# A change to a kernel

A Trainium2 kernel in raw Bass. Each change is traced through the code before it is run; then its result is given, and at the end why.

## The inputs

From the reference program:

~~~python
kernel_name = 'mk_gnn_resnorm_d4_gnn_r8_f2c5f4'
~~~

The reference program's inputs, by name, type and shape:

~~~text
x: float32 [12500, 64]
src: int32 [200000]
dst: int32 [200000]
edge_attr_64: float32 [200000, 64]
edge_type_8: int32 [200000]
edge_weight: float32 [200000]
L0_gnn_W_self: float32 [64, 64]
L0_gnn_W_neigh: float32 [64, 64]
L0_gnn_bias: float32 [64]
L1_gnn_W1: float32 [64, 64]
L1_gnn_b1: float32 [64]
L1_gnn_W2: float32 [64, 64]
L1_gnn_b2: float32 [64]
L2_gnn_W: float32 [64, 128]
L2_gnn_b: float32 [64]
L2_gnn_gamma: float32 [64]
L2_gnn_beta: float32 [64]
L3_gnn_W_self: float32 [64, 64]
L3_gnn_b_self: float32 [64]
L3_gnn_W: float32 [8, 64, 64]
L3_gnn_att_src: float32 [8, 64]
L3_gnn_att_dst: float32 [8, 64]
L3_gnn_bias: float32 [8, 64]
~~~

## The kernel

This version passes the check below. Parts that the changes do not touch are left out, as marked.

~~~python
import concourse.bass as bass
from concourse import mybir
from contextlib import ExitStack
N, E, D, R = 12500, 200000, 64, 8
P, S = 125, 8
GE = P * S
G = E // GE
Q = 4
IT = G // Q
W = 128
NW = -(-N // W)
NP = NW * W
FW = 32
BT = 7
NB = NW // BT
BC = BT * W
HB = BC // 2
TAIL = N - (NB - 1) * BC
TAIL_TILES, TAIL_ROWS = TAIL // W, TAIL % W
HROW = 72
T = E // P
SG = 100
# ... lines 23 to 28 left out
def program(nc, x, src_p, dst_p, type_p, weight_p, dst_f, type_f, edge_attr, weights, out):
    f32, i32, i16, bf16 = mybir.dt.float32, mybir.dt.int32, mybir.dt.int16, mybir.dt.bfloat16
    ALU, ACT, AX = mybir.AluOpType, mybir.ActivationFunctionType, mybir.AxisListType
    dram = lambda n, s, d=f32: nc.dram_tensor(n, s, d, kind="Internal").ap()
# ... lines 33 to 38 left out
    alpha_d = dram("alpha_d", (E,))
    run_out_d, run_in_d = dram("run_out_d", (2, P, 2 * R + 2)), dram("run_in_d", (2, P, 2 * R))
    with ExitStack() as ctx:
        sb = lambda n, s, d=f32: ctx.enter_context(nc.sbuf_tensor(n, s, d))
        ps = lambda n, s: ctx.enter_context(nc.psum_tensor(n, s, f32))
        sem = lambda n: ctx.enter_context(nc.semaphore(n))
        ident, iota = sb("ident", [128, 128]), sb("iota", [128, W])
        fine_col, node_col = sb("fine_col", [128, NP // FW]), sb("node_col", [128, NW])
        rel_col = sb("rel_col", [128, R])
        wt = {n: sb("w_" + n, list(s)) for n, s in WEIGHTS}
        wn66, wj66 = sb("wn66", [D + 2, D + 2]), sb("wj66", [D + 2, D])
        wd65, wself65 = sb("wd65", [65, D]), sb("wself65", [65, D])
        sdw, brow = sb("sdw", [D, 2 * R]), sb("brow", [1, D])
        eps_col = sb("eps_col", [128, 1])
        idx = sb("idx", [P, Q, S], i32)
        gat = sb("gat", [P, Q, S, HROW])
# ... lines 55 to 69 stand in the diff
        wint = sb("wint", [1, 3, G], i32)
        xs, xd = sb("xs", [128, 2, BT, D]), sb("xd", [128, 2, BT, D + 1])
        stage, xt = sb("stage", [128, 2, BC]), sb("xt", [65, 2, BC])
        ya, yb, yo = sb("ya", [128, BT, D]), sb("yb", [128, BT, D]), sb("yo", [128, 2, BT, D])
        r1, r2 = sb("r1", [128, BT]), sb("r2", [128, BT])
        sd, self_w = sb("sd", [128, BT, 2 * R]), sb("self_w", [128, BT, R])
        bn, bnm = sb("bn", [D, 25, 6]), sb("bnm", [D, 6])
        trip_flat = trip[0:P, :, :, :].rearrange("p g s c -> p (g s c)")
        scan_flat = trip_s[0:P, :, :].rearrange("p t c -> p (t c)")
        dtab3 = trip_s[:, :, :].rearrange("p t c -> p (t c)").bitcast(bf16)[:, 0:NW * 6 * R]\
            .rearrange("p (w c k r) -> p w c k r", w=NW, c=2, k=3)
        src_i, type_i, dst_i = [trip_flat.bitcast(i32)[:, k * T:(k + 1) * T] for k in range(3)]
        dstn_i = scan_flat.bitcast(i32)[:, 0:T]
# ... lines 83 to 90 stand in the diff
        scan_dst_i, scan_type_i = fwd.bitcast(i32), rtype.bitcast(i32)
        run_row = gat[0:1, :, :, :].rearrange("a q s c -> a (q s c)")[:, 0:P * (2 * R + 2)]\
            .rearrange("a (p c) -> a p c", p=P)
        carry_row = ea[0:1, :, :, :].rearrange("a q s d -> a (q s d)")[:, 0:P * 2 * R].rearrange("a (p c) -> a p c", p=P)
        init_row = oh[0:1, :, :, :].rearrange("a u s w -> a (u s w)")[:, 0:P * 2 * R].rearrange("a (p c) -> a p c", p=P)
        score, gap, self_score, self_gap = trip_s[0:P, :, 0], trip_s[0:P, :, 1], trip_s[0:P, :, 2], off
        oht_tile = oht[:, :].rearrange("n (p s) -> n p s", s=S)
        p_sum, p_tr = ps("p_sum", [128, 2, 512]), ps("p_tr", [128, 2, 512])
        p_a, p_b = ps("p_a", [128, 2, 512]), ps("p_b", [128, 2, 512])
        p_tr_flat = p_tr[:, :, :].rearrange("p a c -> p (a c)")
        s_load = [sem(f"s_load{k}") for k in range(6)]
# ... lines 102 to 106 left out
        s_gat = [sem(f"s_gat{q}") for q in range(Q)]
        s_free = [sem(f"s_free{q}") for q in range(Q)]
        s_ea = [sem(f"s_ea{q}") for q in range(Q)]
        s_hest = [sem(f"s_hest{q}") for q in range(Q)]
        s_held = [sem(f"s_held{q}") for q in range(Q)]
        s_pre, s_msg = sem("s_pre"), sem("s_msg")
        s_oh = [[sem(f"s_oh{n}_{h}") for h in range(2)] for n in range(5)]
        s_agg = [sem(f"s_agg{n}") for n in range(5)]
        s_sum = [sem(f"s_sum{n}") for n in range(5)]
        s_acc, s_scan_copy = sem("s_acc"), sem("s_scan_copy")
# ... lines 117 to 120 left out
        s_ein, s_eout, s_alpha, s_alphad, s_alphal = [sem(n) for n in
                                                      ("s_ein", "s_eout", "s_alpha", "s_alphad", "s_alphal")]
        NS = 6
        s_tail = sem("s_tail")
        s_xs = [sem(f"s_xs{u}") for u in range(2)]
        s_xfree = [sem(f"s_xfree{n}") for n in range(NS)]
        s_tr = {n: sem(f"s_tr{n}") for n in (0, 1, 2, 4, 5)}
        s_stage = {n: sem(f"s_stage{n}") for n in (0, 1, 2, 4, 5)}
        s_mid = {n: sem(f"s_mid{n}") for n in (1, 2, 3, 5)}
# ... lines 130 to 132 left out
        s_y = {n: sem(f"s_y{n}") for n in (0, 1, 3, 4, 5)}
        s_yst = [sem(f"s_yst{u}") for u in range(2)]
        s_yfree = {n: sem(f"s_yfree{n}") for n in (0, 1, 3, 4, 5)}
        s_table = sem("s_table")
# ... lines 137 to 142 stand in the diff
        block = ctx.enter_context(nc.Block())
        class Chain:
            def __init__(self, eng, s):
                self.eng, self.s, self.n = eng, s, 0
            def start(self):
                self.eng.sem_clear(self.s)
                self.n = 0
            def add(self, ins):
                ins.then_inc(self.s, 1)
                self.n += 1
# ... lines 153 to 157 left out
        def wait_reg(eng, s, v):
            eng.wait_ge(s, v)
            eng.sem_inc(s_turn, 1)
        def group_windows(eng, table, g):
            v = eng.value_load(win[0:1, table, bass.ds(g, 1)], min_val=0, max_val=(NW * G << 16) - 1)
            return eng.snap((v >> 7) & 511), eng.snap((v & 127) + 1), eng.snap(v >> 16)
        def within(v, most):
            return nc.s_assert_within(v, 0, most, skip_runtime_bounds_check_because=(
                "a group's last window holds its largest dst, which is below N"))
        def two_step(eng, first, second):
            def snap(v):
                return v if isinstance(v, int) else eng.snap(v)
            first(0, 0, 0)
            with eng.Fori(0, NI - 1) as it:
                first(it, 1, snap(it * 2 + 1))
                second(it, 0, snap(it * 2))
                first(snap(it + 1), 0, snap(it * 2 + 2))
                second(it, 1, snap(it * 2 + 1))
            first(NI - 1, 1, NB - 1)
            for u in range(2):
                second(NI - 1, u, NB - 2 + u)
        def rows(table, b):
# ... lines 180 to 185 stand in the diff
        Y = {0: x1_d, 1: x2_d, 3: x3_d, 5: out}
        NI = NB // 2
        stored = {0: 0, 1: 1, 3: 2, 4: 3, 5: 4}
        @block.sync
        def _(sp):
# ... lines 191 to 197 stand in the diff
            sp.dma_start(type_i, type_p.rearrange(flat)).then_inc(s_load[4], 16)
            sp.dma_start(dstn_i, dst_f.rearrange("(p t) -> p t", p=P)).then_inc(s_load[5], 16)
            for name, _ in WEIGHTS:
# ... lines 201 to 207 left out
            sp.dma_start(key_d.rearrange(flat), src_i).then_inc(s_keyst, 16)
            sp.dma_start(dst16_d.rearrange("(p t) -> p t", p=P), dst16).then_inc(s_keyst, 16)
            def refill(n, q, it, source):
                wait_reg(sp, s_free[q], it + (2 + IT * n))
                sp.dma_start(idx[:, q, :], source[:, bass.ds(it * Q + (Q + q), 1), :]
                             .rearrange("p a s -> p (a s)")).then_inc(s_idx[q], 16)
            def first_indices(n, source):
                for q in range(Q):
                    sp.wait_ge(s_free[q], IT * n + 1)
                    sp.dma_start(idx[:, q, :], source[:, q, :]).then_inc(s_idx[q], 16)
            def dense_io(n):
                r0 = (NB - 1) * BC
                def load(u, b):
                    sp.dma_start(xs[:, u, :, :], rows(X[n], b)).then_inc(s_xs[u], 16)
                def load_last():
# ... lines 223 to 227 left out
                    sp.dma_start(xs[:, 1, 0:TAIL_TILES, :], x[r0:r0 + TAIL_TILES * W, :]
                                 .rearrange("(t p) d -> p t d", p=W)).then_inc(s_xs[1], 16)
# ... lines 230 to 243 left out
                def turn(it, final):
                    for u in range(2):
# ... lines 246 to 251 left out
                        wait_reg(sp, s_xfree[n], b + 3)
# ... lines 253 to 256 left out
                        if n != 2:
                            wait_reg(sp, s_yst[u], it * 16 + 16 * (1 + NI * stored[n]))
                            sp.sem_inc(s_yfree[n], 1)
                if n:
                    sp.wait_ge(s_xfree[n - 1], NB + 2)
# ... lines 262 to 276 left out
                for u in range(2):
                    sp.wait_ge(s_yst[u], 16 * NI * (1 + stored[n]))
# ... lines 279 to 323 left out
            sp.dma_start(trip_d.rearrange("(g p e) -> p g e", g=G, p=P),
                         trip[0:P, :, :, :].rearrange("p g s c -> p g (s c)")).then_inc(s_tripd, 16)
# ... lines 326 to 335 left out
                             init_row.rearrange("a p c -> a (p c)")).then_inc(s_rund, 16)
                sp.wait_ge(s_rund, 64 * k + 48)
                sp.dma_start(run_in[:, :], run_in_d[k, :, :]).then_inc(s_rund, 16)
# ... lines 339 to 345 stand in the diff
            with sp.Fori(0, IT - 1) as it:
                for q in range(Q):
                    wait_reg(sp, s_free[q], it + (2 + 4 * IT))
                    sp.dma_start(he_slot[q], he_d[bass.ds(it * Q + (Q + q), 1), :, :]
                                 .rearrange("a p e -> (a p) e")).then_inc(s_held[q], 16)
            dense_io(5)
        @block.gpsimd
        def _(pool):
# ... lines 354 to 358 left out
            nc.gpsimd.iota(iota[:, :], pattern=[[1, W]], base=0, channel_multiplier=0, **exact).then_inc(s_const, 1)
# ... lines 360 to 363 left out
            nc.gpsimd.iota(rel_col[:, :], pattern=[[1, R]], base=0, channel_multiplier=0, **exact).then_inc(s_const, 1)
            def gather_pass(n, table, width):
                with pool.Fori(0, IT) as it:
                    for q in range(Q):
                        wait_reg(pool, s_idx[q], it * 16 + 16 * (1 + IT * n))
                        wait_reg(pool, s_free[q], it + (1 + IT * n))
                        for s in range(S):
# ... lines 371 to 373 left out
                            ).then_inc(s_gat[q], 16)
            gather_pass(0, x, D)
            for n, table in ((1, x1_d), (2, x2_d)):
                pool.wait_ge(s_table, n)
                gather_pass(n, table, D)
# ... lines 379 to 394 stand in the diff
                wait_reg(act, s_sqrt_in[n], b * per + (k + 1))
                if k == per - 1:
                    nc.scalar.activation(r2[:, :], r2[:, :], ACT.Sqrt, bias=eps_col[:, 0:1], scale=1.0 / D)\
                        .then_inc(s_sqrt[n], 1)
                else:
                    nc.scalar.activation(r1[:, :], r1[:, :], ACT.Sqrt).then_inc(s_sqrt[n], 1)
            act.wait_ge(s_vconst, 2)
            act.wait_ge(s_sum[0], 1)
# ... lines 403 to 415 left out
            with act.Fori(0, IT) as it:
                for q in range(Q):
                    wait_reg(act, s_pre, it * Q + (q + 1))
                    nc.scalar.activation(msg[:, q % 2, :, 0:D], ea[:, q, :, :], ACT.Relu).then_inc(s_msg, 1)
                    wait_reg(act, s_msg, it * Q + (G + q + 1))
                    act.sem_inc(s_free[q], 1)
            def hidden(it, u, b):
                wait_reg(act, s_mid[1], b + 1)
                for h, bank in ((0, p_a), (1, p_b)):
                    ins = nc.scalar.activation(xt[0:D, u, h * HB:(h + 1) * HB], bank[0:D, u, 0:HB], ACT.Relu,
                                               bias=wt["b1"][:, 0:1])
                ins.then_inc(s_act[1], 1)
# ... lines 428 to 438 left out
            def scale_shift(it, u, b):
                wait_reg(act, s_mid[3], b + 1)
# ... lines 441 to 444 left out
            with act.Fori(0, NI) as it:
                for u in range(2):
# ... lines 447 to 451 left out
                    for t in range(u, BT, 2):
                        m = (BT * u + t) // 2
                        wait_reg(act, s_h[0][0], it * BT + (m + 1))
                        nc.scalar.activation(hst[:, u, t, :, 0:D],
                                             p_a[:, 0, :].rearrange("p (r d) -> p r d", r=R), ACT.Copy)\
                            .then_inc(s_hc[0][0], 1)
                    wait_reg(act, s_hc[0][0], it * BT + (m + 2))
                    act.sem_inc(s_act[4], 1)
            act.wait_ge(s_zero, 2)
            def free_slot(q, it):
                wait_reg(act, s_scan_copy, it * Q + (q + 1))
                wait_reg(act, s_hest[q], it * 16 + 16)
                act.sem_inc(s_free[q], 1)
            with act.Fori(0, IT) as it:
                for q in range(Q):
                    wait_reg(act, s_gat[q], it * 128 + 128 * (1 + 3 * IT))
                    act.dma_start(he_d[bass.ds(it * Q + q, 1), :, :].rearrange("a p e -> (a p) e"),
                                  gat[:, q, :, :].rearrange("p s c -> p (s c)")).then_inc(s_hest[q], 16)
                    nc.scalar.activation(trip[0:P, bass.ds(it * Q + q, 1), :, 0].rearrange("p a s -> p (a s)"),
                                         gat[:, q, :, D], ACT.Copy).then_inc(s_scan_copy, 1)
# ... lines 472 to 474 left out
            act.wait_ge(s_scan_copy, G)
            act.sem_inc(s_trip, 1)
            for k, (dst, srcv) in enumerate(((score, gap), (self_score, self_gap))):
                act.wait_ge(s_ein, k + 1)
                nc.scalar.activation(dst, srcv, ACT.Exp).then_inc(s_eout, 1)
# ... lines 480 to 482 left out
        def _(pe):
            pe.wait_ge(s_const, 2)
            pe.wait_ge(s_cols, 1)
            for c in range(4):
                for a in range(2):
                    at = (c % 2) * G + a * SG
                    ins = nc.tensor.matmul(p_a[0:1, c // 2, at:at + SG], wcols[:, c, a:a + 1], ident[0:SG, 0:SG],
# ... lines 490 to 492 left out
            for r in range(R):
                ins = nc.tensor.matmul(p_b[0:D, 0, 2 * r:2 * r + 2], wt["wrt"][:, r * D:(r + 1) * D],
# ... lines 495 to 498 left out
            def sum_pass(n, width, ready, lhs):
                with pe.Fori(0, IT) as it:
                    for q in range(Q):
                        _, cnt, cum = group_windows(pe, 0, it * Q + q)
                        ready(it, q)
                        with pe.Fori(0, cnt) as k:
                            for s in range(S):
                                if s % (S // 2) == 0:
                                    pe.wait_ge(s_oh[n][s // (S // 2)], cum + k + 1)
                                ins = nc.tensor.matmul(p_sum[0:width, 0, 0:W], lhs(q, s), oh[:, 0, s, :],
                                                       start=(s == 0), stop=(s == S - 1))
                            ins.then_inc(s_agg[n], 1)
            def transposes(n, width, src):
                for t in range(BT):
                    ins = nc.tensor.transpose(p_tr[0:width, t // 4, (t % 4) * W:(t % 4 + 1) * W], src(t), ident[:, :])
# ... lines 514 to 516 left out
            sum_pass(0, D + 2, lambda it, q: wait_reg(pe, s_msg, it * Q + (q + 1)), lambda q, s: msg[:, q % 2, s, 0:D + 2])
            with pe.Fori(0, NI) as it:
                for u in range(2):
                    b = pe.snap(it * 2 + u)
                    wait_reg(pe, s_xs[u], it * 16 + 16 * (1 + NI * 0))
# ... lines 522 to 524 left out
                    wait_reg(pe, s_xfree[0], b + 1)
                    for t in range(BT):
                        nc.tensor.matmul(p_a[:, u, t * D:(t + 1) * D], tile(xt, u, t, D + 1), wt["ws65"][:, :],
                                         start=True, stop=True)
                        ins = nc.tensor.matmul(p_b[:, u, t * 66:(t + 1) * 66], tile(stage, u, t, 66), wn66[:, :],
                                               start=True, stop=True)
                    ins.then_inc(s_mm[0], 1)
            sum_pass(1, D, lambda it, q: wait_reg(pe, s_msg, it * Q + (G + q + 1)), lambda q, s: msg[:, q % 2, s, 0:D])
            def layer1(it, u, b):
                wait_reg(pe, s_xs[u], it * 16 + 16 * (1 + NI * 1))
# ... lines 535 to 537 left out
                wait_reg(pe, s_xfree[1], b + 1)
                for h, bank in ((0, p_a), (1, p_b)):
                    ins = nc.tensor.matmul(bank[0:D, u, 0:HB], wt["w1"][:, :],
                                           stage[0:D, u, h * HB:(h + 1) * HB], start=True, stop=True)
                ins.then_inc(s_mid[1], 1)
            def layer2(it, u, b):
                wait_reg(pe, s_act[1], b + 1)
                for t in range(BT):
                    ins = nc.tensor.matmul(p_a[:, u, t * D:(t + 1) * D], tile(xt, u, t, D + 1),
                                           wt["w2b"][:, :], start=True, stop=True)
                ins.then_inc(s_mm[1], 1)
            two_step(pe, layer1, layer2)
            sum_pass(2, D, lambda it, q: wait_reg(pe, s_gat[q], it * 128 + 128 * (1 + 2 * IT)),
                     lambda q, s: gat[:, q, s, 0:D])
            pe.wait_ge(s_sum[2], 1)
            with pe.Fori(0, NI) as it:
                for u in range(2):
# ... lines 555 to 559 left out
                    wait_reg(pe, s_mid[2], b + 1)
                    for h, bank in ((0, p_a), (1, p_b)):
                        nc.tensor.matmul(bank[0:D, u, 0:HB], wd65[:, :], stage[0:D + 1, u, h * HB:(h + 1) * HB],
                                         start=True, stop=False)
                        ins = nc.tensor.matmul(bank[0:D, u, 0:HB], wj66[:, :], sum_t[0:D + 2, nodes(b, HB, h * HB)],
                                               start=False, stop=True)
                    ins.then_inc(s_mm[2], 1)
            with pe.Fori(0, NI) as it:
                for u in range(2):
                    b = pe.snap(it * 2 + u)
                    wait_reg(pe, s_mid[3], b + 3)
                    wait_reg(pe, s_xfree[3], b + 1)
                    for t in range(BT):
                        ins = nc.tensor.transpose(p_b[:, u, t * D:(t + 1) * D], tile(xt, u, t, D), ident[0:D, 0:D])
                    ins.then_inc(s_mm[3], 1)
            with pe.Fori(0, NI) as it:
                for u in range(2):
                    b = pe.snap(it * 2 + u)
                    wait_reg(pe, s_xs[u], it * 16 + 16 * (1 + NI * 4))
# ... lines 579 to 581 left out
                    wait_reg(pe, s_xfree[4], b + 1)
# ... lines 583 to 585 left out
                    for t in range(BT):
                        k, m = (BT * u + t) % 2, (BT * u + t) // 2
                        wait_reg(pe, s_hc[0][k], it * BT + (m + 1))
                        ins = nc.tensor.matmul(p_a[:, k, :], tile(xt, u, t, D), wt["wcat"][:, :],
                                               start=True, stop=True)
                        ins.then_inc(s_h[0][k], 1)
                    wait_reg(pe, s_h[0][k], it * BT + (m + 1))
                    pe.sem_inc(s_mm[4], 1)
            with pe.Fori(0, IT) as it:
                for q in range(Q):
                    first, cnt, cum = group_windows(pe, 1, it * Q + q)
                    with pe.Fori(0, cnt) as k:
                        wait_reg(pe, s_oh[3][0], cum + k + 1)
                        w = within(first + k, NW - 1)
                        table = dtab3[:, bass.ds(w, 1), :, :, :].rearrange("p a c k r -> p (a c k r)")
                        for s in range(S):
# ... lines 602 to 609 stand in the diff
                    wait_reg(pe, s_xs[u], it * 16 + 16 * (1 + NI * 5))
                    wait_reg(pe, s_stage[5], b + 1)
                    transposes(5, D, lambda t: xs[:, u, t, :])
                    wait_reg(pe, s_stage[5], b + 2)
                    wait_reg(pe, s_xfree[5], b + 1)
                    for t in range(BT):
                        nc.tensor.matmul(p_a[:, u, t * D:(t + 1) * D], tile(xt, u, t, D + 1), wself65[:, :],
                                         start=True, stop=True)
                        ins = nc.tensor.matmul(p_b[:, u, t * HROW:(t + 1) * HROW], tile(stage, u, t, HROW),
                                               ident[0:HROW, 0:HROW], start=True, stop=True)
                    ins.then_inc(s_mid[5], 1)
                    for t in range(BT):
                        k, m = (BT * u + t) % 2, (BT * u + t) // 2
                        wait_reg(pe, s_hc[1][k], it * BT + (m + 1))
                        ins = nc.tensor.matmul(p_sum[:, k, :], tile(xt, u, t, D), wt["wcat"][:, :],
                                               start=True, stop=True)
                        ins.then_inc(s_h[1][k], 1)
                    wait_reg(pe, s_h[1][k], it * BT + (m + 1))
                    pe.sem_inc(s_mm[5], 1)
        @block.vector
# ... lines 630 to 637 stand in the diff
                for s in group:
                    dve.sem_inc(s, credit)
            for s in (s_tr[2], s_mid[2], s_mid[3]):
                dve.sem_inc(s, 2)
            for n in range(2):
                for k in range(2):
                    dve.sem_inc(s_hc[n][k], 1)
# ... lines 645 to 647 left out
            vec.memset(msg[:, :, :, D + 1], 1.0).then_inc(s_vconst, 1)
            vec.memset(xs[:, :, :, :], 0.0).then_inc(s_vconst, 1)
            ch.start()
            dve.wait_ge(s_load[0], 16)
# ... lines 652 to 654 left out
            for table, shift in ((0, 5), (1, 7)):
                lo, steps = ends_i[:, 2, :], ends_i[:, 3, :]
                ch(vec.tensor_single_scalar(lo, ends_i[:, 0, :], shift, op=ALU.arith_shift_right))
                ch(vec.tensor_copy(wcols[:, 2 * table, :], lo))
                ch(vec.scalar_tensor_tensor(out=steps, in0=wcols[:, 2 * table, :], scalar=-float(1 << shift),
                                            in1=ends_g[:, 1, :], op0=ALU.mult, op1=ALU.add))
                ch(vec.tensor_single_scalar(steps, steps, 7, op=ALU.arith_shift_right))
# ... lines 662 to 668 stand in the diff
            for table in range(2):
                first, more, before, upto_g = (wrows[:, 2 * table, :], wrows[:, 2 * table + 1, :],
                                               wrows[:, 4, :], wrows[:, 5, :])
                ch(vec.tensor_scalar_add(upto_g, more, 1.0))
                ch(vec.tensor_tensor_scan(before, wones[:, :], upto_g, 0.0, ALU.mult, ALU.add))
                ch(vec.tensor_tensor(before, before, upto_g, ALU.subtract))
                for c, rowv in enumerate((first, more, before)):
                    ch.add(vec.tensor_copy(wint[:, c, :], rowv))
                ch.wait()
# ... lines 678 to 684 stand in the diff
            ch.add(vec.tensor_copy(wn66[:, :], ident[0:D + 2, 0:D + 2]))
            ch(vec.memset(wj66[:, :], 0.0))
            ch.add(vec.tensor_copy(wj66[0:D, :], wt["wj"][:, :]))
            ch.add(vec.tensor_tensor(wd65[0:D, :], wt["wi"][:, :], wt["wj"][:, :], ALU.subtract))
# ... lines 689 to 692 left out
            dve.wait_ge(s_sdw, 1)
            ch(vec.tensor_copy(sdw[:, :].rearrange("d (c r) -> d c r", c=2),
                               p_b[0:D, 0, 0:2 * R].rearrange("d (r c) -> d c r", c=2)))
# ... lines 696 to 707 stand in the diff
                    half = S // 2
                    for h in range(2):
                        dst = dstf[:, bass.ds(g, 1), h * half:(h + 1) * half].rearrange("p a s -> p (a s)")
                        vec.scalar_tensor_tensor(
                            out=oh[:, 0, h * half:(h + 1) * half, :], in0=bc(dst.unsqueeze(2), P, half, W),
                            scalar=fine_col[0:P, bass.ds(at, 1)], in1=bc(iota[0:P, :].unsqueeze(1), P, half, W),
                            op0=ALU.subtract, op1=ALU.is_equal).then_inc(s_oh[n][h], 1)
# ... lines 715 to 720 stand in the diff
                with dve.Fori(0, IT) as it:
                    for q in range(Q):
                        g = it * Q + q
                        first, cnt, cum = group_windows(dve, 0, g)
                        prepare(it, q, g)
                        sum_windows(n, width, g, first, cnt, cum)
# ... lines 727 to 750 stand in the diff
                ch(vec.tensor_tensor(ya[:, :, :], ya[:, :, :], bc(r2[:, :].unsqueeze(2), 128, BT, D), ALU.subtract))
                ch(vec.tensor_tensor(yb[:, :, :], ya[:, :, :], ya[:, :, :], ALU.mult))
                ch(vec.tensor_reduce(out=r2[:, :], in_=yb[:, :, :], op=ALU.add, axis=AX.X))
                dve.sem_inc(s_sqrt_in[n], 1)
                wait_reg(dve, s_sqrt[n], b * (2 if n == 0 else 1) + (2 if n == 0 else 1))
                ch(vec.reciprocal(r2[:, :], r2[:, :]))
                wait_reg(dve, s_yfree[n], b + 1)
                vec.tensor_tensor(yo[:, u, :, :], ya[:, :, :], bc(r2[:, :].unsqueeze(2), 128, BT, D), ALU.mult)\
                    .then_inc(s_y[n], 1)
                wait_reg(dve, s_y[n], b + 1)
# ... lines 761 to 767 stand in the diff
                    ch.start()
                    wait_reg(dve, s_mm[0], b + 3)
                    own, nb = bank(p_a, u, D), bank(p_b, u, D + 2)
                    ch.add(vec.tensor_copy(deg[:, bass.ds(b * BT, BT)], nb[:, :, D + 1]))
                    ch(vec.tensor_scalar_max(r1[:, :], nb[:, :, D], 1e-8))
# ... lines 773 to 782 left out
                    wait_reg(dve, s_xs[u], it * 16 + 16 * (1 + NI * 0))
                    ch(vec.tensor_tensor(ya[:, :, :], ya[:, :, :], xs[:, u, :, :], ALU.add))
                    dve.sem_inc(s_xfree[0], 1)
                    layer_norm(0, b, u)
            def prepare1(it, q, g):
                wait_reg(dve, s_gat[q], it * 128 + 128 * (1 + IT))
                wait_reg(dve, s_ea[q], it * 16 + 16)
                vec.tensor_tensor(ea[:, q, :, :], ea[:, q, :, :], gat[:, q, :, 0:D], ALU.add).then_inc(s_pre, 1)
# ... lines 791 to 795 left out
            def finish(n, p):
                def residual(it, u, b):
                    ch.start()
                    wait_reg(dve, s_mm[n], b + 3)
                    wait_reg(dve, s_xs[u], it * 16 + 16 * (1 + NI * n))
                    ch(vec.tensor_tensor(ya[:, :, :], bank(p, u, D), xs[:, u, :, :], ALU.add))
                    dve.sem_inc(s_xfree[n], 1)
# ... lines 803 to 807 left out
            sum_pass(2, D, prepare2, lambda q: dve.sem_inc(s_free[q], 1))
            def scale_rows(it, u, b):
                wait_reg(dve, s_xs[u], it * 16 + 16 * (1 + NI * 2))
# ... lines 811 to 816 left out
                dve.sem_inc(s_xfree[2], 1)
            def keep_h(it, u, b):
                wait_reg(dve, s_mm[2], b + 3)
                vec.tensor_copy(sum_t[0:D, nodes(b, HB)], p_a[0:D, u, 0:HB])
                vec.tensor_copy(sum_t[0:D, nodes(b, HB, HB)], p_b[0:D, u, 0:HB]).then_inc(s_mid[2], 1)
            two_step(dve, scale_rows, keep_h)
            dve.wait_ge(s_mid[2], NB + 2)
# ... lines 824 to 835 left out
            def leaky(it, u, b):
                wait_reg(dve, s_act[3], b + 1)
                vec.scalar_tensor_tensor(out=xt[0:D, u, :], in0=stage[0:D, u, :], scalar=0.01,
                                         in1=stage[0:D, u, :], op0=ALU.mult, op1=ALU.max).then_inc(s_mid[3], 1)
            two_step(dve, leaky, finish(3, p_b))
            ch.start()
            dve.wait_ge(s_y[3], NB)
# ... lines 843 to 845 left out
            with dve.Fori(0, NI) as it:
                for u in range(2):
# ... lines 848 to 850 left out
                    for t in range(1 - u, BT, 2):
                        m = (BT * u + t) // 2
                        wait_reg(dve, s_h[0][1], it * BT + (m + 1))
                        vec.tensor_copy(hst[:, u, t, :, 0:D], p_a[:, 1, :].rearrange("p (r d) -> p r d", r=R))\
                            .then_inc(s_hc[0][1], 1)
                    wait_reg(dve, s_mm[4], b + 3)
                    ch(vec.tensor_copy(sd[:, :, :], bank(p_sum, u, 2 * R)))
                    dve.sem_inc(s_xfree[4], 1)
                    table = dtab[:, bass.ds(b * BT, BT), :]
# ... lines 860 to 864 left out
                    wait_reg(dve, s_hc[0][1], it * BT + (m + 2))
# ... lines 866 to 868 left out
            table = dtab[:, :, :].rearrange("p w (c r) -> p w c r", c=2)
# ... lines 870 to 889 left out
            for m_ in masks:
                ch.add(vec.tensor_scalar(m_, m_, 1.0, BIG, ALU.subtract, ALU.mult))
            ch.add(vec.tensor_copy(runs[:, 2 * R:2 * R + 2], ends[:, :]))
            ch.wait()
            with dve.Fori(0, IT) as it:
                for q in range(Q):
# ... lines 896 to 902 stand in the diff
                        w = dve.snap(within(first + k, NW - 1))
                        ch2 = Chain(dve, s_vch)
                        ch2.start()
                        vec.tensor_scalar(oht[:, 0:GE], drow[:, q % 2, :], node_col[:, bass.ds(w, 1)], None,
                                          ALU.is_equal).then_inc(s_oh[3][0], 1)
                        wait_reg(dve, s_agg[3], cum + k + 1)
# ... lines 909 to 915 stand in the diff
                    dve.sem_inc(s_drused, 1)
            dve.sem_inc(s_trip, 1)
            ch.start()
# ... lines 919 to 997 left out
            with dve.Fori(0, R) as r:
# ... lines 999 to 1007 left out
                ch2(vec.scalar_tensor_tensor(out=fwd, in0=rtype, scalar=rel_col[0:P, bass.ds(r, 1)], in1=fwd,
                                             op0=ALU.is_equal, op1=ALU.mult))
                ch2(vec.tensor_tensor(best, best, fwd, ALU.add))
            ch.start()
            ch(vec.reciprocal(best, best))
# ... lines 1013 to 1043 stand in the diff
    from concourse.bass_utils import run_bass_kernel_spmd
    nc = bacc.Bacc("TRN2", target_bir_lowering=False, num_devices=1)
    arrays = {}
    def given(name, a):
# ... lines 1048 to 1072 left out
~~~

## The check

Each version is built for the chip and then run in the instruction-level simulator with its race detector on. The run must end, and the outputs must be finite and agree with the reference within bounds. A version can fail by a data race, a semaphore race, a deadlock, NaN or inf, wrong values, a read of memory that it has not written, or a refusal by the build. The simulator fills memory that was never written with NaN and refuses most reads of bytes that still belong to an earlier tile.

## Change 1, to the kernel above

~~~diff
--- before.py
+++ after.py
@@ -55,15 +55,15 @@
         ea = sb("ea", [P, Q, S, D])
         msg = sb("msg", [P, 2, S, HROW])
         oh = sb("oh", [P, 2, S, W])
-        dstf, edge_w, typef = sb("dstf", [P, G, S]), sb("edge_w", [P, G, S]), sb("typef", [P, G, S])
+        dstf, edge_w, typef = [sb(n, [P, G + 1, S]) for n in ("dstf", "edge_w", "typef")]
         trip, trip_s = sb("trip", [128, G, S, 3]), sb("trip_s", [128, T, 3])
         drow, oht = sb("drow", [128, 2, GE], i16), sb("oht", [128, S * W], bf16)
-        toh, sel, sel2 = sb("toh", [P, S, R]), sb("sel", [P, S, 2, 3 * R]), sb("sel2", [P, S, 2])
+        toh, sel, sel2 = sb("toh", [P, 2, S, R]), sb("sel", [P, S, 2, 3 * R]), sb("sel2", [P, S, 2])
         ends, runs, run_in = sb("ends", [P, 2]), sb("runs", [P, 2 * R + 2]), sb("run_in", [P, 2 * R])
         sum_t = sb("sum_t", [128, NP + W - FW])
         deg = sb("deg", [128, NW])
         dtab = sb("dtab", [128, NW, 2 * R])
-        win = sb("win", [1, 2, G], i32)
+        win = sb("win", [1, 2, G + 1], i32)
         link_row = sb("link_row", [1, 4, P + 1])
         ends_g, ends_i = sb("ends_g", [SG, 2, 2]), sb("ends_i", [SG, 4, 2], i32)
         wcols, wrows, wones = sb("wcols", [SG, 4, 2]), sb("wrows", [1, 6, G]), sb("wones", [1, G])
@@ -83,8 +83,9 @@
         dst16 = scan_flat[:, 2 * T:2 * T + T // 2].bitcast(i16)
         stat_i = oh[0:SG, :, :, :].rearrange("p a s w -> p (a s w)")[:, 0:2 * GE].bitcast(i32)
         stat_i = stat_i.rearrange("p (a e) -> p a e", a=2)
-        self_h = trip[:, :, :, :].rearrange("p g s c -> p (g s c)")[:, 0:BT * R * D]\
-            .rearrange("p (t r d) -> p t r d", t=BT, r=R)
+        self_h = [flat[:, 0:BT * R * D].rearrange("p (t r d) -> p t r d", t=BT, r=R)
+                  for flat in (trip[:, :, :, :].rearrange("p g s c -> p (g s c)"),
+                               trip_s[:, :, :].rearrange("p t c -> p (t c)"))]
         hst = sum_t[:, 0:2 * BT * R * HROW].rearrange("p (u t r c) -> p u t r c", u=2, t=BT, r=R)
         rtype, brk_f, brk_b, lead, trail, val, fwd = [sum_t[0:P, k * T:(k + 1) * T] for k in range(7)]
         bwd, best, off = [trip_flat[:, k * T:(k + 1) * T] for k in range(3)]
@@ -137,6 +138,8 @@
         s_bn, s_bnr, s_bnc = sem("s_bn"), sem("s_bnr"), sem("s_bnc")
         s_h = [[sem(f"s_h{n}_{k}") for k in range(2)] for n in range(2)]
         s_hc = [[sem(f"s_hc{n}_{k}") for k in range(2)] for n in range(2)]
+        s_more = sem("s_more")
+        s_group = sem("s_group")
         s_self, s_selfsum = sem("s_self"), sem("s_selfsum")
         s_vch, s_pch = sem("s_vch"), sem("s_pch")
         s_turn = sem("s_turn")
@@ -180,6 +183,10 @@
             return table[bass.ds(b * BC, BC), :].rearrange("(t p) d -> p t d", p=W)
         def of_group(buf, g):
             return buf[:, bass.ds(g, 1), :].rearrange("p a s -> p (a s)")
+        def bc(ap, *shape):
+            return ap.to_broadcast(list(shape))
+        def by_tile(ap, width):
+            return bc(ap.unsqueeze(2), P, S, width)
         def nodes(b, width=BC, at=0):
             return bass.ds(b * BC + at, width)
         X = [x, x1_d, x2_d, x2_d, x3_d, x3_d]
@@ -191,7 +198,7 @@
             flat = "p g s -> p (g s)"
             sp.dma_start(stat_i, dst_f.rearrange("(a g e) -> g a e", a=2, g=SG)).then_inc(s_load[0], 16)
             sp.dma_start(dst_i, dst_p.rearrange(flat)).then_inc(s_load[1], 16)
-            sp.dma_start(edge_w[:, :, :].rearrange(flat), weight_p.rearrange(flat)).then_inc(s_load[2], 16)
+            sp.dma_start(edge_w[:, 0:G, :].rearrange(flat), weight_p.rearrange(flat)).then_inc(s_load[2], 16)
             for q in range(Q):
                 sp.dma_start(idx[:, q, :], src_p[:, q, :]).then_inc(s_idx[q], 16)
             sp.dma_start(src_i, src_p.rearrange(flat)).then_inc(s_load[3], 16)
@@ -339,7 +346,7 @@
             sp.wait_ge(s_alpha, 1)
             sp.dma_start(alpha_d.rearrange("(p t) -> p t", p=P), val).then_inc(s_alphad, 16)
             sp.wait_ge(s_alphad, 16)
-            sp.dma_start(edge_w[:, :, :], alpha_d.rearrange("(g p s) -> p g s", g=G, p=P)).then_inc(s_alphal, 16)
+            sp.dma_start(edge_w[:, 0:G, :], alpha_d.rearrange("(g p s) -> p g s", g=G, p=P)).then_inc(s_alphal, 16)
             he_slot = [gat[:, q, :, :].rearrange("p s c -> p (s c)") for q in range(Q)]
             for q in range(Q):
                 sp.dma_start(he_slot[q], he_d[q, :, :]).then_inc(s_held[q], 16)
@@ -379,16 +386,30 @@
             pool.wait_ge(s_table, 4)
             pool.wait_ge(s_keyst, 32)
             gather_pass(3, rel_d, HROW)
-            with pool.Fori(0, NB) as b:
-                wait_reg(pool, s_self, b + 1)
-                width = R * D // 2
-                v = self_h[:, :, :, :].rearrange("p t r d -> p t (r d)")
-                for step in range(3):
-                    nc.gpsimd.tensor_tensor(v[:, :, 0:width], v[:, :, 0:width], v[:, :, width:2 * width], ALU.add)\
-                        .then_inc(s_pch, 1)
-                    wait_reg(pool, s_pch, b * 3 + (step + 1))
-                    width //= 2
-                pool.sem_inc(s_selfsum, 1)
+            pool.wait_ge(s_alphal, 16)
+            with pool.Fori(0, IT) as it:
+                for q in range(Q):
+                    g = it * Q + q
+                    alpha = of_group(edge_w, g)
+                    wait_reg(pool, s_group, it * Q + (q + 1))
+                    wait_reg(pool, s_held[q], it * 16 + 16)
+                    nc.gpsimd.tensor_tensor(msg[:, q % 2, :, 0:D], gat[:, q, :, 0:D], by_tile(alpha, D), ALU.mult)
+                    wait_reg(pool, s_oh[4][0], it * Q + (q + 1))
+                    nc.gpsimd.tensor_tensor(msg[:, q % 2, :, D:HROW], toh[:, q % 2, :, :], by_tile(alpha, R), ALU.mult)\
+                        .then_inc(s_msg, 1)
+                    wait_reg(pool, s_msg, it * Q + (2 * G + q + 1))
+                    pool.sem_inc(s_free[q], 1)
+            with pool.Fori(0, NI) as it:
+                for u in range(2):
+                    wait_reg(pool, s_self, it * 2 + (u + 1))
+                    width = R * D // 2
+                    v = self_h[u].rearrange("p t r d -> p t (r d)")
+                    for step in range(3):
+                        nc.gpsimd.tensor_tensor(v[:, :, 0:width], v[:, :, 0:width], v[:, :, width:2 * width], ALU.add)\
+                            .then_inc(s_pch, 1)
+                        wait_reg(pool, s_pch, it * 6 + (u * 3 + step + 1))
+                        width //= 2
+                    pool.sem_inc(s_selfsum, 1)
         @block.scalar
         def _(act):
             def square_root(n, b, k, per):
@@ -602,8 +623,22 @@
                             ins = nc.tensor.matmul(p_sum[:, 0, s * 6 * R:(s + 1) * 6 * R], oht_tile[:, :, s], table,
                                                    start=True, stop=True)
                         ins.then_inc(s_agg[3], 1)
-            sum_pass(4, HROW, lambda it, q: wait_reg(pe, s_msg, it * Q + (2 * G + q + 1)),
-                     lambda q, s: msg[:, q % 2, s, :])
+            with pe.Fori(0, IT) as it:
+                for q in range(Q):
+                    u = q % 2
+                    def window(ready):
+                        for s in range(S):
+                            if s % (S // 2) == 0:
+                                ready(s // (S // 2))
+                            ins = nc.tensor.matmul(p_sum[0:HROW, u, 0:W], msg[:, u, s, :], oh[:, u, s, :],
+                                                   start=(s == 0), stop=(s == S - 1))
+                        ins.then_inc(s_agg[4], 1)
+                    _, cnt, cum = group_windows(pe, 0, it * Q + q)
+                    wait_reg(pe, s_msg, it * Q + (2 * G + q + 1))
+                    window(lambda h: wait_reg(pe, s_oh[4][h], it * Q + (q + 1)))
+                    with pe.If(cnt > 1):
+                        with pe.Fori(1, cnt) as k:
+                            window(lambda h: None if h else wait_reg(pe, s_more, cum + k + 1))
             with pe.Fori(0, NI) as it:
                 for u in range(2):
                     b = pe.snap(it * 2 + u)
@@ -630,8 +665,6 @@
         def _(dve):
             ch = Chain(dve, s_vch)
             vec = nc.vector
-            def bc(ap, *shape):
-                return ap.to_broadcast(list(shape))
             for q in range(Q):
                 dve.sem_inc(s_free[q], 1)
             for group, credit in ((s_xfree, 2), (s_mm, 2), (s_stage.values(), 1), (s_yfree.values(), 2)):
@@ -662,7 +695,9 @@
                 ch(vec.tensor_copy(wcols[:, 2 * table + 1, :], steps))
             dve.sem_inc(s_cols, 1)
             dve.wait_ge(s_load[1], 16)
-            vec.tensor_copy(dstf[:, :, :].rearrange("p g s -> p (g s)"), dst_i)
+            vec.memset(dstf[:, G, :], 0.0)
+            vec.memset(win[:, :, G], 0)
+            vec.tensor_copy(dstf[:, 0:G, :].rearrange("p g s -> p (g s)"), dst_i)
             dve.wait_ge(s_rows, 1)
             ch(vec.tensor_copy(wrows[:, 0:2, :], p_a[0:1, 0, 0:2 * G].rearrange("a (c g) -> a c g", c=2)))
             ch(vec.tensor_copy(wrows[:, 2:4, :], p_a[0:1, 1, 0:2 * G].rearrange("a (c g) -> a c g", c=2)))
@@ -678,7 +713,7 @@
                 ch(vec.tensor_single_scalar(wint[:, 0, :], wint[:, 0, :], 7, op=ALU.logical_shift_left))
                 ch(vec.tensor_single_scalar(wint[:, 2, :], wint[:, 2, :], 16, op=ALU.logical_shift_left))
                 ch(vec.tensor_tensor(wint[:, 0, :], wint[:, 0, :], wint[:, 1, :], ALU.bitwise_or))
-                ch(vec.tensor_tensor(win[:, table, :], wint[:, 0, :], wint[:, 2, :], ALU.bitwise_or))
+                ch(vec.tensor_tensor(win[:, table, 0:G], wint[:, 0, :], wint[:, 2, :], ALU.bitwise_or))
             dve.sem_inc(s_win, 1)
             dve.wait_ge(s_const, 6)
             dve.wait_ge(s_wload, 16 * len(WEIGHTS))
@@ -696,12 +731,11 @@
             dve.wait_ge(s_load[3], 16)
             dve.wait_ge(s_load[4], 16)
             dve.wait_ge(s_load[5], 16)
-            ch.add(vec.tensor_copy(typef[:, :, :].rearrange("p g s -> p (g s)"), type_i))
+            vec.memset(typef[:, G, :], 0.0)
+            ch.add(vec.tensor_copy(typef[:, 0:G, :].rearrange("p g s -> p (g s)"), type_i))
             ch.add(vec.scalar_tensor_tensor(out=src_i, in0=src_i, scalar=float(R), in1=type_i, op0=ALU.mult, op1=ALU.add))
             ch(vec.tensor_copy(dst16, dstn_i))
             dve.sem_inc(s_key, 1)
-            def by_tile(ap, width):
-                return bc(ap.unsqueeze(2), P, S, width)
             def sum_windows(n, width, g, first, cnt, cum):
                 with dve.Fori(0, cnt) as k:
                     at = dve.snap(within(first + k * (W // FW), (N - 1) // FW))
@@ -715,6 +749,46 @@
                     wait_reg(dve, s_agg[n], cum + k + 1)
                     part = sum_t[0:width, bass.ds(at * FW, W)]
                     vec.tensor_tensor(part, part, p_sum[0:width, 0, 0:W], ALU.add).then_inc(s_acc, 1)
+            def piped_pass(width):
+                half = S // 2
+                def one_hot(u, g, at, h, dones):
+                    dst = dstf[:, bass.ds(g, 1), h * half:(h + 1) * half].rearrange("p a s -> p (a s)")
+                    ins = vec.scalar_tensor_tensor(
+                        out=oh[:, u, h * half:(h + 1) * half, :], in0=bc(dst.unsqueeze(2), P, half, W),
+                        scalar=fine_col[0:P, bass.ds(at, 1)], in1=bc(iota[0:P, :].unsqueeze(1), P, half, W),
+                        op0=ALU.subtract, op1=ALU.is_equal)
+                    if dones[h] is not None:
+                        ins.then_inc(dones[h], 1)
+                def add(u, at, done):
+                    wait_reg(dve, s_agg[4], done)
+                    part = sum_t[0:width, bass.ds(at * FW, W)]
+                    vec.tensor_tensor(part, part, p_sum[0:width, u, 0:W], ALU.add).then_inc(s_acc, 1)
+                def first_window(u, g):
+                    at = within(group_windows(dve, 0, g)[0], (N - 1) // FW)
+                    vec.tensor_tensor(toh[:, u, :, :], by_tile(of_group(typef, g), R),
+                                      bc(rel_col[0:P, :].unsqueeze(1), P, S, R), ALU.is_equal)
+                    for h in range(2):
+                        one_hot(u, g, at, h, s_oh[4])
+                for _ in range(2):
+                    dve.sem_inc(s_group, 1)
+                ch.start()
+                ch(vec.memset(sum_t[0:width, :], 0.0))
+                first_window(0, 0)
+                with dve.Fori(0, IT) as it:
+                    for q in range(Q):
+                        g = it * Q + q
+                        first, cnt, cum = group_windows(dve, 0, g)
+                        first_window(1 - q % 2, g + 1)
+                        add(q % 2, within(first, (N - 1) // FW), cum + 1)
+                        dve.sem_inc(s_more, 1)
+                        with dve.If(cnt > 1):
+                            with dve.Fori(1, cnt) as k:
+                                at = dve.snap(within(first + k * (W // FW), (N - 1) // FW))
+                                for h in range(2):
+                                    one_hot(q % 2, g, at, h, (None, s_more))
+                                add(q % 2, at, cum + k + 1)
+                        dve.sem_inc(s_group, 1)
+                vec.memset(r1[:, :], 0.0).then_inc(s_sum[4], 1)
             def sum_pass(n, width, prepare, done=None):
                 ch.start()
                 ch(vec.memset(sum_t[0:max(width, D + 2), :], 0.0))
@@ -727,24 +801,14 @@
                         if done:
                             done(q)
                 vec.memset(r1[:, :], 0.0).then_inc(s_sum[n], 1)
-            def weighted(n):
-                landed, per, base = (s_gat, 16 * S, 0) if n == 0 else (s_held, 16, 0)
-                count = 0 if n == 0 else 2 * G
-                def prepare(it, q, g):
-                    wait_reg(dve, landed[q], it * per + per)
-                    w = of_group(edge_w, g)
-                    if n == 0:
-                        vec.tensor_copy(msg[:, q % 2, :, D], w)
-                    else:
-                        ch.start()
-                        ch(vec.tensor_tensor(toh[:, :, :], by_tile(of_group(typef, g), R),
-                                             bc(rel_col[0:P, :].unsqueeze(1), P, S, R), ALU.is_equal))
-                        vec.tensor_tensor(msg[:, q % 2, :, D:HROW], toh[:, :, :], by_tile(w, R), ALU.mult)
-                    vec.tensor_tensor(msg[:, q % 2, :, 0:D], gat[:, q, :, 0:D], by_tile(w, D), ALU.mult)\
-                        .then_inc(s_msg, 1)
-                    wait_reg(dve, s_msg, it * Q + (count + q + 1))
-                    dve.sem_inc(s_free[q], 1)
-                return prepare
+            def weighted(it, q, g):
+                wait_reg(dve, s_gat[q], it * 16 * S + 16 * S)
+                w = of_group(edge_w, g)
+                vec.tensor_copy(msg[:, q % 2, :, D], w)
+                vec.tensor_tensor(msg[:, q % 2, :, 0:D], gat[:, q, :, 0:D], by_tile(w, D), ALU.mult)\
+                    .then_inc(s_msg, 1)
+                wait_reg(dve, s_msg, it * Q + (q + 1))
+                dve.sem_inc(s_free[q], 1)
             def layer_norm(n, b, u):
                 ch(vec.tensor_reduce(out=r2[:, :], in_=ya[:, :, :], op=ALU.add, axis=AX.X))
                 ch(vec.tensor_scalar(r2[:, :], r2[:, :], 1.0 / D, None, ALU.mult))
@@ -761,7 +825,7 @@
             def bank(p, u, width):
                 return p[:, u, 0:BT * width].rearrange("p (t d) -> p t d", t=BT)
             dve.wait_ge(s_load[2], 16)
-            sum_pass(0, D + 2, weighted(0))
+            sum_pass(0, D + 2, weighted)
             with dve.Fori(0, NI) as it:
                 for u in range(2):
                     b = dve.snap(it * 2 + u)
@@ -896,7 +960,7 @@
                     g = it * Q + q
                     first, cnt, cum = group_windows(dve, 1, g)
                     ch.start()
-                    ch(vec.tensor_tensor(toh[:, :, :], by_tile(of_group(typef, g), R),
+                    ch(vec.tensor_tensor(toh[:, 0, :, :], by_tile(of_group(typef, g), R),
                                          bc(rel_col[0:P, :].unsqueeze(1), P, S, R), ALU.is_equal))
                     wait_reg(dve, s_drow[q % 2], it * 32 + 16 * (1 + q // 2))
                     with dve.Fori(0, cnt) as k:
@@ -909,7 +973,7 @@
                         ch2(vec.tensor_tensor(
                             sel[:, :, :, :].rearrange("p s c (k r) -> p s (c k) r", k=3),
                             p_sum[0:P, 0, 0:S * 6 * R].rearrange("p (s c r) -> p s c r", s=S, c=6),
-                            bc(toh[:, :, :].unsqueeze(2), P, S, 6, R), ALU.mult))
+                            bc(toh[:, 0, :, :].unsqueeze(2), P, S, 6, R), ALU.mult))
                         ch2(vec.tensor_reduce(out=sel2[:, :, :], in_=sel[:, :, :, :], op=ALU.add, axis=AX.X))
                         part = trip[0:P, bass.ds(g, 1), :, 1:3].rearrange("p a s c -> p (a s) c")
                         ch2(vec.tensor_tensor(part, part, sel2[:, :, :], ALU.add))
@@ -1013,31 +1077,33 @@
             ch(vec.tensor_tensor(val, score, best, ALU.mult))
             dve.sem_inc(s_alpha, 1)
             dve.wait_ge(s_alphal, 16)
-            sum_pass(4, HROW, weighted(4))
-            with dve.Fori(0, NI) as it:
-                for u in range(2):
-                    b = dve.snap(it * 2 + u)
-                    ch.start()
-                    wait_reg(dve, s_mid[5], b + 1)
-                    own, nb = bank(p_a, u, D), bank(p_b, u, HROW)
-                    ch(vec.tensor_scalar(self_w[:, :, :], nb[:, :, D:HROW], -1.0, 1.0, ALU.mult, ALU.add))
-                    for t in range(BT):
-                        k, m = (BT * u + t) % 2, (BT * u + t) // 2
-                        wait_reg(dve, s_h[1][k], it * BT + (m + 1))
-                        vec.tensor_tensor(self_h[:, t, :, :], p_sum[:, k, :].rearrange("p (r d) -> p r d", r=R),
-                                          bc(self_w[:, t, :].unsqueeze(2), 128, R, D), ALU.mult)\
-                            .then_inc(s_hc[1][k], 1)
-                    for k in range(2):
-                        m = (BT * u + BT - 1 - (BT * u + BT - 1 + k) % 2) // 2
-                        wait_reg(dve, s_hc[1][k], it * BT + (m + 2))
-                    dve.sem_inc(s_self, 1)
-                    wait_reg(dve, s_xs[u], it * 16 + 16 * (1 + NI * 5))
-                    ch(vec.tensor_tensor(ya[:, :, :], xs[:, u, :, :], own, ALU.add))
-                    ch(vec.tensor_tensor(ya[:, :, :], ya[:, :, :], nb[:, :, 0:D], ALU.add))
-                    dve.sem_inc(s_xfree[5], 1)
-                    wait_reg(dve, s_selfsum, b + 1)
-                    ch(vec.tensor_tensor(ya[:, :, :], ya[:, :, :], self_h[:, :, 0, :], ALU.add))
-                    layer_norm(5, b, u)
+            piped_pass(HROW)
+            def scale_self(it, u, b):
+                ch.start()
+                wait_reg(dve, s_mid[5], b + 1)
+                nb = bank(p_b, u, HROW)
+                ch(vec.tensor_scalar(self_w[:, :, :], nb[:, :, D:HROW], -1.0, 1.0, ALU.mult, ALU.add))
+                for t in range(BT):
+                    k, m = (BT * u + t) % 2, (BT * u + t) // 2
+                    wait_reg(dve, s_h[1][k], it * BT + (m + 1))
+                    vec.tensor_tensor(self_h[u][:, t, :, :], p_sum[:, k, :].rearrange("p (r d) -> p r d", r=R),
+                                      bc(self_w[:, t, :].unsqueeze(2), 128, R, D), ALU.mult)\
+                        .then_inc(s_hc[1][k], 1)
+                for k in range(2):
+                    m = (BT * u + BT - 1 - (BT * u + BT - 1 + k) % 2) // 2
+                    wait_reg(dve, s_hc[1][k], it * BT + (m + 2))
+                dve.sem_inc(s_self, 1)
+            def finish5(it, u, b):
+                ch.start()
+                own, nb = bank(p_a, u, D), bank(p_b, u, HROW)
+                wait_reg(dve, s_xs[u], it * 16 + 16 * (1 + NI * 5))
+                ch(vec.tensor_tensor(ya[:, :, :], xs[:, u, :, :], own, ALU.add))
+                ch(vec.tensor_tensor(ya[:, :, :], ya[:, :, :], nb[:, :, 0:D], ALU.add))
+                dve.sem_inc(s_xfree[5], 1)
+                wait_reg(dve, s_selfsum, b + 1)
+                ch(vec.tensor_tensor(ya[:, :, :], ya[:, :, :], self_h[u][:, :, 0, :], ALU.add))
+                layer_norm(5, b, u)
+            two_step(dve, scale_self, finish5)
 def kernel(**inputs):
     import numpy as np
     import concourse.bacc as bacc
~~~

### Trace

1. The hunks, in order.
- Buffers: `dstf`, `edge_w`, `typef` gain a group G; `toh` gets two slots; `win` gains column G.
- `self_h` becomes two views, on `trip` and `trip_s`.
- Semaphores `s_more`, `s_group`. `bc`, `by_tile` move outward, `of_group` is reused.
- SP: DMAs into `edge_w` name `0:G`.
- Pool: the weighting of pass 4 moves here (`msg`, `gat`, `toh`, `s_held`, `s_free`, `s_msg`); the self sums alternate u.
- PE: pass 4 uses `p_sum` bank u and `oh[:, u]`, waiting on `s_oh[4]` or `s_more`.
- DVE set-up: memsets of the extra rows, `win[:, table, 0:G]`.
- DVE: `piped_pass`; `weighted` reduced to pass 0; `toh[:, 0]` in pass 3; the last dense phase split into `scale_self` and `finish5` under `two_step`.

2. Space and shapes. Growth is 3·32 bytes, 256 bytes for `toh` and 8 for `win`, about 360 bytes: small. A `self_h` view holds 7·8·64 = 3584 floats; `trip` and `trip_s` hold 200·24 = 4800 and 1600·3 = 4800. They fit on 128 partitions.

3. Is the look-ahead past the last group backed by data? At g = 199, `first_window(1 - q % 2, g + 1)` reads group 200. `vec.memset(win[:, :, G], 0)`, `vec.memset(dstf[:, G, :], 0.0)` and `vec.memset(typef[:, G, :], 0.0)` write it, and the later chained instructions are waited for. `at` is 0, within 390. It leaves `s_oh[4]` at 201, which no wait needs. Closed.

4. Pool, group g. It waits `s_group` >= g+1. DVE gives 2 credits and one per finished group, so groups up to g-2 must be finished. Group 0 passes with 2, group 2 needs 3, which group 0 supplies; group 199 needs 200, so 198 finished. Finished means DVE passed `wait_reg(dve, s_agg[4], done)` for that group's windows, so PE has read `msg[:, u]`. `s_held[q]` at `it*16+16` covers `gat`, `s_alphal` covers `edge_w`. The operands are all SBUF, legal for GpSimd. The two products write disjoint columns 0:64 and 64:72, and the second read of `toh` follows `s_oh[4][0]` >= g+1, raised by the one-hot after the `toh` write. Pool waits for its own `s_msg` before `s_free`. Closed.

5. `s_free[q]`: credit 1 plus four passes of IT gives 4·IT+1; after Pool's first increment 4·IT+2, the SP refill's wait at it = 0. At it = 48 the refill asks 4·IT+50, supplied by Pool's 49th. Counts agree. `s_msg` runs 2G+1 up to 3G, with Pool the only incrementer in this pass.

6. `toh` reuse: `first_window(g+1)` overwrites the slot of group g-1. DVE passed `s_agg[4]` for g-1, which PE raised after `s_msg` for g-1, which Pool raised after reading `toh`. Closed. `oh[:, 1-u]` is covered by the same `s_agg` wait.

7. `s_more`: before group g it holds cum. `dve.sem_inc(s_more, 1)` makes cum+1; the second half one-hot of window k makes cum+k+1. PE waits cum+k+1 at half 0. For cum = 5, cnt = 3: 6, 7, 8, and PE asks 7 and 8. Only one window is outstanding, because `add` waits `s_agg` before the next. Closed. Deadlock: `first_window(g+1)` has no wait, so PE and Pool always get their one-hots; closed.

8. PSUM banks: PE group g+1 writes bank 1-u while DVE reads bank u. The last reader of bank 1-u, the add of g-1, was issued before the one-hots of g+1 whose completion PE waits for, and VectorE is a strict FIFO by the Trainium skill's TensorE page. No collision or overwrite.

9. Are successive adds into `sum_t` ordered? `part` is read and written by `vec.tensor_tensor(part, part, p_sum[0:width, u, 0:W], ALU.add).then_inc(s_acc, 1)`. In the old form the order was add(k), one-hots of k+1 raising `s_oh`, PE, `s_agg`, then add(k+1). The wait on `s_agg` therefore proved that an instruction issued after add(k) had completed, and so add(k) too.
New order with cnt = 1: one-hot(1), add(0), one-hot(2), add(1). Add(1) waits for `s_agg` of group 1. PE raises that after `s_oh[4]` at 2, met by one-hot(1), issued before add(0), and after `s_msg` at 2G+2.

10. Does the Pool path carry add(0)? Pool's group 1 needs `s_group` >= 2, met by the two starting credits. In general group g+1 needs the credit of group g-1, and that credit is a bare `dve.sem_inc`, a sequencer instruction, which the Trainium skill's PSUM page says is no completion signal. So add(g) reaches add(g+1) through no semaphore. `s_acc` is raised by the add, but no printed line in the pass waits on it. The completion of one-hot(g+2), which would show add(g) finished, is not awaited by DVE before add(g+1).

11. Do the parts overlap? A group holds 1000 edges, and 200 groups share 12500 nodes, about 62 nodes each, while a part is 128 columns. Neighbouring groups' starts lie about two fine steps of 32 apart, so typical parts share around 64 columns on 72 partitions. The second add reads columns that the first writes.

12. Does queue order close it? The Trainium skill's VectorE page says the DRAIN does not make a same-engine read-after-write safe, and that a semaphore or one intervening DVE op removes the measured staleness. Three ops (`toh` and two one-hots) sit between, so values on the chip would likely be right. A race detector goes by ordering, however. The surrounding code waits after each dependent DVE instruction through `ch(...)`, the memset of `sum_t` included, and the former loop had the transitive wait. Within a group with cnt > 1 the order is held: one-hot(k), issued after add(k-1), raises `s_more` and PE awaits it. The gap is only across a group boundary, 199 times.

13. Dense phase: `two_step` runs scale(0), scale(1), finish(0), scale(2), finish(1). PE block 2 needs `s_xfree[5]` >= 3, given by finish(0), so it advances. `self_w` is reused only after the `s_hc[1]` waits. `self_h[u]` is reused after finish(b) with its chained read. `s_pch` counts 6·it+3·u+step+1, three per block. `s_selfsum` is b+1. Last block 13: `s_pch` ends at 42. First writes into `p_sum` depend on staging lines that are left out. Closed as far as printed.

14. Weighing. Buffer reuse, counts and banks hold. The one open access is the read of `sum_t` by add(g+1) after the write by add(g), with no completion wait between them since the one-hot was hoisted. It is met at groups 0 and 1 on every schedule, and the forecast is a data race report; the residual doubt is whether in-order VectorE execution satisfies the detector.

Verdict before the run: it fails with a data race (chance of passing: 40 in 100).

### Result

The version failed with a data race.

~~~text
RaceCondition: Single-core race (core 0)
READ(sum_t) without proper synchronization with prior op WRITE(sum_t) which is DVE instruction #4885, but this READ is only synchronized with DVE instructions through #4884.
Prior Instruction I-6240 : DVE TensorTensor out=[dt.float32@sum_t_set:R[DVE_tmp_6249][[12640, 72], [1, 128]]] in=[dt.float32@sum_t_set:R[DVE_tmp_6249][[12640, 72], [1, 128]], dt.float32@p_sum_set:[[1024, 72], [1, 128]]] op=AluOpType.add  update:S[s_acc]++1
Current Instruction I-6358 : DVE TensorTensor out=[dt.float32@sum_t_set:R[DVE_tmp_6367][[12640, 72], [1, 128]]] in=[dt.float32@sum_t_set:R[DVE_tmp_6367][[12640, 72], [1, 128]], dt.float32@p_sum_set+512:[[1024, 72], [1, 128]]] op=AluOpType.add  update:S[s_acc]++1
~~~

## Trying a fix

Steps 9 and 10 found this: the add on `p_sum_set+512`, bank 1, reads `sum_t` ordered only through DVE #4884, while the prior group's add, #4885, writes it. The repair must await each add's completion before the next; a fresh count `s_part` does so and keeps the look-ahead.

~~~diff
--- before.py
+++ after.py
@@ -139,5 +139,5 @@
         s_h = [[sem(f"s_h{n}_{k}") for k in range(2)] for n in range(2)]
         s_hc = [[sem(f"s_hc{n}_{k}") for k in range(2)] for n in range(2)]
-        s_more = sem("s_more")
+        s_more, s_part = sem("s_more"), sem("s_part")
         s_group = sem("s_group")
         s_self, s_selfsum = sem("s_self"), sem("s_selfsum")
@@ -760,8 +760,9 @@
                     if dones[h] is not None:
                         ins.then_inc(dones[h], 1)
-                def add(u, at, done):
-                    wait_reg(dve, s_agg[4], done)
+                def add(u, at, before):
+                    wait_reg(dve, s_part, before)
+                    wait_reg(dve, s_agg[4], before + 1)
                     part = sum_t[0:width, bass.ds(at * FW, W)]
-                    vec.tensor_tensor(part, part, p_sum[0:width, u, 0:W], ALU.add).then_inc(s_acc, 1)
+                    vec.tensor_tensor(part, part, p_sum[0:width, u, 0:W], ALU.add).then_inc(s_part, 1)
                 def first_window(u, g):
                     at = within(group_windows(dve, 0, g)[0], (N - 1) // FW)
@@ -780,5 +781,5 @@
                         first, cnt, cum = group_windows(dve, 0, g)
                         first_window(1 - q % 2, g + 1)
-                        add(q % 2, within(first, (N - 1) // FW), cum + 1)
+                        add(q % 2, within(first, (N - 1) // FW), cum)
                         dve.sem_inc(s_more, 1)
                         with dve.If(cnt > 1):
@@ -787,5 +788,5 @@
                                 for h in range(2):
                                     one_hot(q % 2, g, at, h, (None, s_more))
-                                add(q % 2, at, cum + k + 1)
+                                add(q % 2, at, cum + k)
                         dve.sem_inc(s_group, 1)
                 vec.memset(r1[:, :], 0.0).then_inc(s_sum[4], 1)
~~~

Exactly `cum` adds precede a group's first window and `cum + k` precede its window k, so each add starts after all earlier writes of `sum_t`. Each awaited add is already issued, so no new deadlock arises. The risks are a left-out line that counts `s_acc`, and the dense phase: if ScalarE's left-out order takes block 0's square root before staging block 1, `two_step` deadlocks there. Both look less likely than a pass. Chance of passing: 73 in 100.

The patched version passed the check.

The run confirms that the order supplied by `s_part` satisfies the detector and that the dense phase ends under `two_step`; it was not run on a chip. The patch cures the fault. It gives up no look-ahead: `first_window` is still issued before the add. Within a group of several windows the new wait repeats an order that `s_more` already gave. The deadlock risk in the forecast guessed at left-out ScalarE lines, and the run did not bear it out.

## Why change 1 failed

The rule behind the message: a DVE read counts as ordered only after DVE instructions whose completion a wait or an explicit drain has shown. Before the change each one-hot was issued after the previous add, so the `s_agg` wait that followed it covered that add.

A chip would probably be unharmed: the Trainium skill's VectorE page says one intervening DVE op removed the measured stale reads, and three stand between. That is measurement of other operands, and this kernel was not run on a chip.

The trace in hindsight. The forecast was right. Steps 9 and 10 decided it, and they hold. Step 10 also notes that no printed line in the pass waits on the count that the add raises; the patched version supplies such a count and waits on it. The result settles the doubt in step 14 about in-order execution: the detector does not accept it. Step 11's shared 64 columns are an estimate from averages, and step 13 rests partly on left-out staging lines; the passing run supports the latter in the simulator. The trace named no second fault, and the patched version showed none.

To carry over. When a producer step is hoisted ahead of an accumulate to pipeline a loop, recheck which completed instruction the accumulate's wait proves: a wait that used to cover the previous accumulate may now stop one instruction short of it.
